# Local-attention feed-forward blocks around a causal attention layer with residuals

A Trainium2 kernel in raw Bass, and a series of changes to it. Each change is traced through the code, then its result is given.

The kernel runs `ffn_block` for `which` 0 and 1 and `causal_block`, with the activations held in `K.x` and `K.y`. Each `ffn_block` normalises, then has two layers that project to q, k and v, rotate, attend in windows of 64 over 16 tiles of 128 rows, and apply a gated MLP. `causal_block` walks 16 work items from `WORK`, issuing row-maximum units, score pairs and shared jobs in bank `MISC` on the tensor engine while the vector and scalar engines read the banks. Every engine runs its own program, and semaphore counts order them: each wait names the count that completed tiles, units, jobs or transfers must have raised. Masks enter as matmuls with an identity: in `ffn_block` the score matmuls accumulate onto them in PSUM, and in `causal_block` they accumulate onto the scores.

## The inputs

The reference program's inputs, by name, type and shape:

~~~text
L0_attn_x: float32 [1, 2048, 128]
L0_attn_W_attn: float32 [128, 384]
L0_attn_b_attn: float32 [384]
L0_attn_W_proj: float32 [128, 128]
L0_attn_b_proj: float32 [128]
L0_ffn_wqkv: float32 [2, 128, 1536]
L0_ffn_q_scale: float32 [2, 64]
L0_ffn_k_scale: float32 [2, 64]
L0_ffn_wo: float32 [2, 512, 128]
L0_ffn_ln_g: float32 [2, 128]
L0_ffn_ln_b: float32 [2, 128]
L0_ffn_w1: float32 [2, 128, 682]
L0_ffn_b1: float32 [2, 682]
L0_ffn_w2: float32 [2, 341, 128]
L0_ffn_b2: float32 [2, 128]
~~~

## The kernel

This version passes the check below. Parts that the changes do not touch are left out, as marked.

~~~python
from contextlib import ExitStack
import numpy as np
import concourse.bass as bass
from concourse import mybir
F32 = mybir.dt.float32
F32R = mybir.dt.float32r
BF16 = mybir.dt.bfloat16
ALU = mybir.AluOpType
ACT = mybir.ActivationFunctionType
AX_X = mybir.AxisListType.X
P = 128
T = 2048
C = 128
NT = T // P
LN_EPS = 1e-5
MASKED = -1.0e30
DEPTH = 2
HEADS, DH, WINDOW = 8, 64, 64
INNER = HEADS * DH
HID = int(C * 4 * 2 / 3)
CH = [(0, 128), (128, 128), (256, HID - 256)]
NC_ = len(CH)
QK_SCALE = 8.0
H2, D2 = 16, 8
SLOT = 32
NG = 4
HG = H2 // NG
NQ = T // 512
MROW = 24
def past(eng, sem, value):
    if isinstance(value, int) and value <= 0:
        return
    eng.wait_ge(sem, value)
def steps(eng, first, last):
    with eng.Fori(first // 2, last // 2) as pair:
        for slot in range(2):
            yield 2 * pair + slot, slot
# ... lines 38 to 45 left out
def ln_stats(nc, K, S, g):
    for i in range(4 * g, 4 * g + 4):
        nc.vector.bn_stats(K.st6[:, i, :], K.x[:, i, :]).then_inc(S["ln_stat"], 1)
# ... lines 49 to 60 left out
def ln_scalar(act, nc, K, S, n):
    act.wait_ge(S["ln_var"], n + 1)
    nc.scalar.activation(K.sd[:, :], K.vare[:, :], ACT.Sqrt).then_inc(S["ln_sd"], 1)
class Keep:
    def __init__(self, nc, stack):
        def sb(name, shape, dt=F32):
            return stack.enter_context(nc.sbuf_tensor(name, shape, dt))
# ... lines 68 to 76 left out
    def rstd_at(self, i):
        return self.rstd[:, :].rearrange("p (i o) -> p i o", o=1)[:, i, :]
def ffn_block(nc, K, S, dram, which):
    with ExitStack() as stack:
        def sb(name, shape, dt=F32):
            return stack.enter_context(nc.sbuf_tensor(f"{name}_{which}", shape, dt))
# ... lines 83 to 98 left out
        PARTS = ((0, 12), (12, NT))
# ... lines 100 to 120 left out
        ps = stack.enter_context(nc.psum_tensor(f"ps_{which}", [P, 8, 512], F32))
# ... lines 122 to 137 left out
        def _(sp):
            def load_qkv(l, L):
                past(sp, S["qkv"], 16 * L)
                past(sp, S["qk_out"], 16 * L)
                sp.dma_start(wqkv[:, :], dram["wqkv"][l]).then_inc(S["w_qkv"], 16)
                sp.dma_start(qks[:, 0, :], dram["q_scale"][l:l + 1, :].partition_broadcast(P)
                             .rearrange("p o d -> p (o d)")).then_inc(S["w_qkv"], 16)
                sp.dma_start(qks[:, 1, :], dram["k_scale"][l:l + 1, :].partition_broadcast(P)
                             .rearrange("p o d -> p (o d)")).then_inc(S["w_qkv"], 16)
            def load_wo(l, L):
                past(sp, S["wo_mm"], 16 * L)
                sp.dma_start(wo[:, :, :], dram["wo"][l].rearrange("(b p) n -> p b n", p=P)).then_inc(S["w_o"], 16)
            def load_mlp(l, L):
                past(sp, S["w2_mm"], 4 * L)
                past(sp, S["gelu"], 12 * L)
                past(sp, S["gate"], 12 * L)
                col = lambda ap: ap.rearrange("(p o) -> p o", o=1)
                sp.dma_start(w1[:, :], dram["w1"][l]).then_inc(S["w_mlp"], 16)
                sp.dma_start(lng[:, :], col(dram["ln_g"][l])).then_inc(S["w_mlp"], 16)
                sp.dma_start(lnb[:, :], col(dram["ln_b"][l])).then_inc(S["w_mlp"], 16)
                for c, (h0, hc) in enumerate(CH):
                    sp.dma_start(w2[0:hc, c, :], dram["w2"][l, h0:h0 + hc, :]).then_inc(S["w_mlp"], 16)
                    for half in range(2):
                        sp.dma_start(b1[0:hc, half * NC_ + c:half * NC_ + c + 1],
                                     col(dram["b1"][l, half * HID + h0:half * HID + h0 + hc])
                                     ).then_inc(S["w_mlp"], 16)
                hc = CH[-1][1]
                sp.dma_start(w2[hc:hc + 1, NC_ - 1, :], dram["b2"][l:l + 1, :]).then_inc(S["w_mlp"], 16)
            if which == 0:
                sp.dma_start(K.x[:, :, :], dram["x"].rearrange("(i p) c -> p i c", p=P)).then_inc(S["x_in"], 16)
                sp.dma_start(K.ident[:, :], dram["ident"]).then_inc(S["consts"], 16)
            load_qkv(0, DEPTH * which)
            sp.dma_start(maskf[:, :, :], dram["local_mask"]).then_inc(S["consts"], 16)
            sp.dma_start(shifts[:, :], dram["shifts"]).then_inc(S["consts"], 16)
            sp.dma_start(rc[:, :, :, :], dram["rope_c"]).then_inc(S["rope_in"], 16)
            sp.dma_start(rs[:, :, :, :, :], dram["rope_s"]).then_inc(S["rope_in"], 16)
            load_wo(0, DEPTH * which)
            load_mlp(0, DEPTH * which)
            for l in range(DEPTH):
                L = DEPTH * which + l
                sp.wait_ge(S["v_out"], 16 * (L + 1))
                if l + 1 < DEPTH:
                    load_qkv(l + 1, L + 1)
                if l == 0:
                    sp.wait_ge(S["v_ones"], 2 * (which + 1))
                for i, p in tiles(sp):
                    past(sp, S["pv"], 16 * L + i - 1)
                    sp.dma_start(vs[:, p], v[:, i + 1]).then_inc(S["v_stage"][p], 16)
                    own, before = (slice(64, P), slice(0, 64)) if p else (slice(0, 64), slice(64, P))
                    sp.dma_start(ve[own, p], v[0:64, i + 1]).then_inc(S["v_stage"][p], 16)
                    sp.dma_start(ve[before, p], v[64:P, i]).then_inc(S["v_stage"][p], 16)
                if l + 1 < DEPTH:
                    load_wo(l + 1, L + 1)
                    load_mlp(l + 1, L + 1)
            if which == 1:
                out = dram["out"].rearrange("(i p) c -> p i c", p=P)
                for g in range(NT // 4):
                    sp.wait_ge(S["x_ffn"], 4 + g + 1)
                    sp.dma_start(out[:, 4 * g:4 * g + 4], K.x[:, 4 * g:4 * g + 4]).then_inc(S["stored"], 16)
                sp.wait_ge(S["stored"], 16 * NT // 4)
        @block.gpsimd
        def _(pool):
            nc.gpsimd.memset(v[:, 1:, :, DH:], 1.0).then_inc(S["v_ones"], 1)
            nc.gpsimd.memset(v[:, 0], 0.0).then_inc(S["v_ones"], 1)
            nc.gpsimd.memset(zrow[:, :], 0.0).then_inc(S["z_set"], 1)
            for l in range(DEPTH):
                L = DEPTH * which + l
                if l == 0:
                    pool.wait_ge(S["rope_in"], 32 * (which + 1))
                for g in groups(pool):
                    pool.wait_ge(S["inv_norm"], 4 * L + g + 1)
                    for j in range(4):
                        i, p = 4 * g + j, j % 2
                        nc.gpsimd.tensor_tensor(
                            qk[:, i].rearrange("p (h d) -> p h d", d=DH),
                            qk[:, i].rearrange("p (h d) -> p h d", d=DH),
                            ss[:, i].rearrange("p (h o) -> p h o", o=1).broadcast_to((P, 2 * HEADS, DH)),
                            ALU.mult).then_inc(S["unit"], 1)
                        pool.wait_ge(S["unit"], 16 * L + i + 1)
                        past(pool, S["rot"], 16 * L + i - 1)
                        nc.gpsimd.tensor_tensor(
                            qk_view(ta[:, p]), qk_view(qk[:, i]),
                            rc[:, i].rearrange("p z (o d) -> p z o d", o=1).broadcast_to((P, 2, 16, DH // 2)),
                            ALU.mult).then_inc(S["cos_part"], 1)
                pool.wait_ge(S["rot"], 16 * (L + 1))
                nc.gpsimd.memset(hid[64:P, :, NC_ - 1, :], 1.0).then_inc(S["hid_ones"], 1)
        @block.vector
        def _(dve):
# ... lines 226 to 230 left out
            ln_vector(dve, nc, K, S, 2 * which)
            dve.wait_ge(S["consts"], 48 + 32 * which)
            if which == 0:
                nc.vector.tensor_copy(K.identb[:, :], K.ident[:, :]).then_inc(S["const_b"], 1)
            nc.vector.tensor_copy(mask[:, :, :], maskf[:, :, :]).then_inc(S["const_b"], 1)
            for l in range(DEPTH):
                L = DEPTH * which + l
                if l > 0:
                    nc.vector.memset(yT[C // 2:C, 0:1], 0.0).then_inc(S["first_zero"], 1)
                def rotate(i, p):
                    dve.wait_ge(S["cos_part"], 16 * L + i + 1)
                    past(dve, S["rot"], 16 * L + i)
                    for z in range(2):
                        half = qk[:, i, z * INNER:(z + 1) * INNER].rearrange("p (h a d) -> p h a d", a=2, d=DH // 2)
                        nc.vector.tensor_tensor(
                            tb[:, z * INNER:(z + 1) * INNER].rearrange("p (h a d) -> p h a d", a=2, d=DH // 2)[:, :, ::-1, :],
                            half,
                            rs[:, i, z].rearrange("p (o a) d -> p o a d", o=1).broadcast_to((P, HEADS, 2, DH // 2)),
                            ALU.mult).then_inc(S["sin_part"], 1)
                    dve.wait_ge(S["sin_part"], 2 * (16 * L + i) + 2)
                    past(dve, S["tq"], 16 * L + i - 1)
                    past(dve, S["tk"], 16 * L + i - 1)
                    nc.vector.tensor_tensor(qk2[:, p], ta[:, p], tb[:, :], ALU.add).then_inc(S["rot"], 1)
                def take_group(g):
                    for j in range(4):
                        i, p = 4 * g + j, j % 2
                        if isinstance(g, int) and i in (NT - 4, NT - 2):
                            rotate(j // 2, j // 2)
                        dve.wait_ge(S["squares"], 16 * L + i + 1)
                        nc.vector.tensor_reduce(ss[:, i], sq[:, p].rearrange("p (h d) -> p h d", d=DH),
                                                AX_X, ALU.add).then_inc(S["sumsq"], 1)
                        dve.wait_ge(S["qkv"], 16 * L + i + 1)
                        nc.vector.tensor_tensor(
                            qk[:, i].rearrange("p (z h d) -> p z h d", z=2, d=DH),
                            ps[:, 2 * p:2 * p + 2].rearrange("p z (h d) -> p z h d", d=DH),
                            qks[:, :, :].rearrange("p z (o d) -> p z o d", o=1).broadcast_to((P, 2, HEADS, DH)),
                            ALU.mult).then_inc(S["qk_out"], 1)
                    four = slice(4 * g, 4 * g + 4) if isinstance(g, int) else bass.ds(4 * g, 4)
                    dve.wait_ge(S["norms"], 4 * L + g + 1)
                    past(dve, S["inv_norm"], 4 * L + g)
                    nc.vector.tensor_scalar(nrm4[:, :, :], nrm[:, four], 1e-12, None,
                                            ALU.max).then_inc(S["norm_max"], 1)
                    dve.wait_ge(S["norm_max"], 4 * L + g + 1)
                    nc.vector.reciprocal(nrm4[:, :, :], nrm4[:, :, :]).then_inc(S["norm_over"], 1)
                    dve.wait_ge(S["norm_over"], 4 * L + g + 1)
                    nc.vector.tensor_scalar(ss[:, four], nrm4[:, :, :], 1.0, None, ALU.mult).then_inc(S["inv_norm"], 1)
                dve.wait_ge(S["w_qkv"], 48 * (L + 1))
                take_group(0)
                with dve.Fori(1, NT // 4 - 1) as g:
                    take_group(g)
                take_group(NT // 4 - 1)
                def soften(i, p):
                    scores = ps[:, 2:4].rearrange("p b (h k) -> p (b h) k", k=P)
                    dve.wait_ge(S["scores"], 16 * L + i + 1)
                    nc.vector.tensor_reduce(mx[:, p], scores, AX_X, ALU.max).then_inc(S["row_max"], 1)
                    dve.wait_ge(S["row_max"], 16 * L + i + 1)
                    past(dve, S["ptr"], 16 * L + i - 1)
                    nc.vector.tensor_tensor(
                        prob[:, p], scores,
                        mx[:, p].rearrange("p (h o) -> p h o", o=1).broadcast_to((P, HEADS, P)),
                        ALU.subtract).then_inc(S["less_max"], 1)
                def normalize(i, p):
                    dve.wait_ge(S["pv"], 16 * L + i + 1)
                    nc.vector.reciprocal(
                        rsum[:, p].rearrange("p (b h o) -> p b h o", b=2, o=1),
                        o_bank(ps)[:, :, :, DH:]).then_inc(S["row_sum"], 1)
                    dve.wait_ge(S["row_sum"], 16 * L + i + 1)
                    past(dve, S["otr"], 16 * L + i)
                    nc.vector.tensor_tensor(
                        ot[:, :].rearrange("p (b h d) -> p b h d", b=2, d=DH), o_bank(ps)[:, :, :, 0:DH],
                        rsum[:, p].rearrange("p (b h o) -> p b h o", b=2, o=1).broadcast_to((P, 2, 4, DH)),
                        ALU.mult).then_inc(S["o_norm"], 1)
                def add_attn(i):
                    dve.wait_ge(S["wo_mm"], 16 * L + i + 1)
                    nc.vector.tensor_tensor(K.y[:, i], K.y[:, i], ps[:, 0, 0:C], ALU.add).then_inc(S["y_attn"], 1)
                def half_stats(i):
                    dve.wait_ge(S["y_attn"], 16 * L + i + 1)
                    for z in range(2):
                        nc.vector.bn_stats(st[:, z, z, i, :], K.y[:, i, z * C // 2:(z + 1) * C // 2]
                                           ).then_inc(S["h_stat"], 1)
                def step(i, p):
                    if not isinstance(i, int) or i < NT:
                        soften(i, p)
                    if not isinstance(i, int) or 2 <= i:
                        add_attn(i - 2)
                    if not isinstance(i, int) or i + 2 < NT:
                        rotate(i + 2, p)
                    if not isinstance(i, int) or 1 <= i <= NT:
                        normalize(i - 1, 1 - p)
                    if not isinstance(i, int) or 2 <= i:
                        half_stats(i - 2)
                for i in range(2):
                    step(i, i)
                for i, p in steps(dve, 2, NT - 2):
                    step(i, p)
                for i in range(NT - 2, NT):
                    step(i, i % 2)
                def half_aggregate(k):
                    a, b = PARTS[k]
                    n = 6 * (b - a)
                    dve.wait_ge(S["exchanged"], 2 * L + k + 1)
                    for out, c0 in ((st[:, 0, 1, a:b], 0), (st[:, 1, 0, a:b], n)):
                        nc.vector.tensor_copy(out, ps[:, 2 + 2 * k, c0:c0 + n].rearrange("p (i s) -> p i s", s=6)
                                              ).then_inc(S["st_in"], 1)
                    if k == 0:
                        dve.wait_ge(S["z_set"], which + 1)
                        dve.wait_ge(S["st_in"], 5 * L + 2)
                        nc.vector.bn_stats(st[0:1, 0, 1, 0, :], zrow[:, 0:C // 2]).then_inc(S["st_in"], 1)
# ... lines 339 to 343 left out
                    nc.vector.tensor_scalar(vareh[:, :, a:b], mvh[:, :, a:b, 1], LN_EPS, None,
                                            ALU.add).then_inc(S["h_var"], 1)
                def half_rstd(k):
                    a, b = PARTS[k]
# ... lines 348 to 358 left out
                def add_mlp(g):
                    dve.wait_ge(S["w2_mm"], 4 * L + g + 1)
                    yg = K.y[:, 4 * g:4 * g + 4].rearrange("p i c -> p (i c)")
                    nc.vector.tensor_tensor(yg, yg, ps[:, 4 + g % 2, :], ALU.add).then_inc(S["y_mlp"], 1)
                    if l == DEPTH - 1:
                        xg = K.x[:, 4 * g:4 * g + 4].rearrange("p i c -> p (i c)")
                        dve.wait_ge(S["y_mlp"], 4 * L + g + 1)
                        nc.vector.scalar_tensor_tensor(out=xg, in0=yg, scalar=0.5, in1=xg,
                                                       op0=ALU.mult, op1=ALU.add).then_inc(S["x_ffn"], 1)
                        if which == 0:
                            dve.wait_ge(S["x_ffn"], g + 1)
# ... lines 370 to 377 left out
                nc.vector.tensor_scalar(zn[:, :], zrow[:, :], mvh[0:1, 0, 0, 0:1], rstdh[0:1, 0, 0:1],
                                        ALU.subtract, ALU.mult).then_inc(S["h_first"], 1)
                add_attn(NT - 1)
                half_stats(NT - 1)
# ... lines 382 to 385 left out
                for g in range(NT // 4):
# ... lines 387 to 389 left out
                    for c, (_, hc) in enumerate(CH):
                        u = NC_ * g + c
                        dve.wait_ge(S["gelu"], 12 * L + u + 1)
                        nc.vector.scalar_tensor_tensor(
                            out=hid[0:hc, g % 2, c, :], in0=ps[0:hc, 2 * (u % 2), :], scalar=b1[0:hc, c:c + 1],
                            in1=gel[0:hc, u % 2, :], op0=ALU.add, op1=ALU.mult).then_inc(S["gate"], 1)
                    if g >= 1:
                        add_mlp(g - 1)
                add_mlp(NT // 4 - 1)
        @block.scalar
        def _(act):
            ln_scalar(act, nc, K, S, 2 * which)
            for l in range(DEPTH):
                L = DEPTH * which + l
# ... lines 404 to 408 left out
                def out_qkv(g):
# ... lines 410 to 419 left out
                    nc.scalar.activation(nrm[:, four], ss[:, four], ACT.Sqrt).then_inc(S["norms"], 1)
                act.wait_ge(S["v_ones"], 2 * (which + 1))
                out_y(0)
                out_y(1)
# ... lines 424 to 428 left out
                def out_turned(i, p, z):
                    act.wait_ge(S["tq" if z == 0 else "tk"], 16 * L + i + 1)
                    past(act, S["scores"], 16 * L + i)
                    nc.scalar.copy(kt[:, :, p, :] if z else qt[:, p], ps[:, z].rearrange("p (c t) -> p c t", t=P)
                                   ).then_inc(S["qt" if z == 0 else "kt"], 1)
                def out_pt(i, p):
                    act.wait_ge(S["ptr"], 16 * L + i + 1)
# ... lines 436 to 444 left out
                def step(i, p):
                    if not isinstance(i, int) or 2 <= i:
                        out_ot(i - 2)
                    if not isinstance(i, int) or 1 <= i <= NT:
                        out_pt(i - 1, 1 - p)
                    if not isinstance(i, int) or i + 1 < NT:
                        out_turned(i + 1, 1 - p, 1)
                    if not isinstance(i, int) or i < NT:
                        exps(i, p)
                    if not isinstance(i, int) or i + 1 < NT:
                        out_turned(i + 1, 1 - p, 0)
# ... lines 456 to 480 left out
                act.wait_ge(S["h_first_tp"], L + 1)
                nc.scalar.activation(hT[64:P, 0:1], ps[64:P, 5, 0:1], ACT.Identity,
                                     bias=lnb[64:P, :], scale=lng[64:P, :]).then_inc(S["hT_first"], 1)
                half_root(1)
                for g in range(NT // 4):
                    if g + 1 < NT // 4:
                        out_ht(g + 1)
                    for c, (_, hc) in enumerate(CH):
                        u = NC_ * g + c
                        act.wait_ge(S["w1_mm"], 12 * L + u + 1)
                        past(act, S["gate"], 12 * L + u - 1)
                        nc.scalar.activation(gel[0:hc, u % 2, :], ps[0:hc, 2 * (u % 2) + 1, :], ACT.Gelu,
                                             bias=b1[0:hc, NC_ + c:NC_ + c + 1]).then_inc(S["gelu"], 1)
        @block.tensor
        def _(pe):
            if which == 0:
                pe.wait_ge(S["consts"], 48)
            for l in range(DEPTH):
                L = DEPTH * which + l
                def turn(L, g):
                    if L % DEPTH == 0:
                        pe.wait_ge(S["ln_y"], 32 * which + 4 * (g + 1))
                    else:
                        pe.wait_ge(S["y_mlp"], 4 * (L - 1) + g + 1)
                        pe.wait_ge(S["hT"], 8 * L)
                    past(pe, S["ht"], 8 * L + 2 * (g - 1))
                    for j in range(4):
                        mm = nc.tensor.transpose(ps[:, 6 + g % 2, j * P:(j + 1) * P], K.y[:, 4 * g + j], K.ident[:, :])
                    mm.then_inc(S["tp"], 1)
                def project(i):
                    p = i % 2
                    pe.wait_ge(S["ht"], 8 * L + 2 * (i // 4 + 1))
# ... lines 513 to 523 left out
                else:
                    pe.wait_ge(S["y_mlp"], 4 * L)
                pe.wait_ge(S["w_qkv"], 48 * (L + 1))
                pe.wait_ge(S["first_zero"], L + 1)
                for i in range(NT):
# ... lines 529 to 532 left out
                def turn_k(i, p):
                    pe.wait_ge(S["rot"], 16 * L + i + 1)
                    past(pe, S["kt"], 16 * L + i)
                    for b in range(4):
                        mm = nc.tensor.transpose(ps[:, 1, b * P:(b + 1) * P],
                                                 qk2[:, p, (4 + b) * P:(5 + b) * P], K.ident[:, :])
                    mm.then_inc(S["tk"], 1)
                def turn_q(i, p):
                    past(pe, S["qt"], 16 * L + i)
                    past(pe, S["y_attn"], 16 * L + i - 2)
                    for b in range(4):
                        mm = nc.tensor.transpose(ps[:, 0, b * P:(b + 1) * P], qk2[:, p, b * P:(b + 1) * P],
                                                 K.ident[:, :])
                    mm.then_inc(S["tq"], 1)
                def score(i, p):
                    pe.wait_ge(S["kt"], 16 * L + i + 1)
                    pe.wait_ge(S["qt"], 16 * L + i + 1)
                    past(pe, S["less_max"], 16 * L + i)
                    variant = (1 if p else 2) if not isinstance(i, int) or i else 0
                    for b in range(2):
                        nc.tensor.matmul(
                            ps[:, 2 + b].rearrange("p (h k) -> p h k", k=P), K.identb[:, :],
                            mask[:, variant].rearrange("p (o k) -> p o k", o=1).broadcast_to((P, 4, P)),
                            start=True, stop=False, skip_group_check=True)
                    for h in range(HEADS):
                        r, b = DH * (h % 2), h // 2
                        out = ps[:, 2 + h % 2, b * P:(b + 1) * P]
                        windows = kt[r:r + DH, b].rearrange("p s (w t) -> p (s w) t", w=2)
                        nc.tensor.matmul(out[0:64, :].rearrange("p (w t) -> p w t", w=2), qt[r:r + DH, p, b, 0:64],
                                         windows[:, 1:3] if p else windows[:, 0:4:3],
                                         start=False, stop=True, skip_group_check=True)
                        mm = nc.tensor.matmul(out[64:P, :], qt[r:r + DH, p, b, 64:P], kt[r:r + DH, b, p, :],
                                              start=False, stop=True, skip_group_check=True)
                    mm.then_inc(S["scores"], 1)
                def turn_p(i, p):
                    pe.wait_ge(S["exps"], 16 * L + i + 1)
                    past(pe, S["pt"], 16 * L + i)
                    for h in range(HEADS):
                        mm = nc.tensor.transpose(ps[:, 4 + h // 4, (h % 4) * P:(h % 4 + 1) * P],
# ... lines 572 to 585 left out
                def turn_o(i, q_out):
                    pe.wait_ge(S["o_norm"], 16 * L + i + 1)
                    pe.wait_ge(S["qt"], q_out)
                    for b in range(4):
                        mm = nc.tensor.transpose(ps[:, 0, b * P:(b + 1) * P], ot[:, b * P:(b + 1) * P], K.ident[:, :])
                    mm.then_inc(S["otr"], 1)
# ... lines 592 to 614 left out
                pe.wait_ge(S["w_o"], 16 * (L + 1))
                pe.wait_ge(S["const_b"], 2 + which)
                pe.wait_ge(S["qk_out"], 16 * L + NT - 1)
                pe.wait_ge(S["squares"], 16 * L + NT - 1)
# ... lines 619 to 702 left out
CHUNKS = (0, 2, 3, 1)
WORK = [(c, g) for c in CHUNKS for g in range(NG)]
def key_steps(n):
    return 4 * (WORK[n][0] + 1)
# ... lines 707 to 709 left out
MAX_BASE = [sum(len(max_units(m)) for m in range(n)) for n in range(len(WORK) + 1)]
KEY_BASE = [sum(key_steps(m) for m in range(n)) for n in range(len(WORK) + 1)]
KEY_STEPS = [(n, kt) for n in range(len(WORK)) for kt in range(key_steps(n))]
# ... lines 713 to 733 left out
MAX_UNITS = [(n, *unit) for n in range(len(WORK)) for unit in max_units(n)]
MAX_AT, MISC_AT = lay_out()
MISC_ORDER = ([("qm", 0), ("qm", 1), ("q", 0)] + [job for job in MISC_AT if job]
              + [("acc", len(WORK) - 1), ("ot", NQ - 1), ("proj", NQ - 1)])
def causal_block(nc, K, S, dram):
    with ExitStack() as stack:
        def sb(name, shape, dt=F32):
            return stack.enter_context(nc.sbuf_tensor(f"c_{name}", shape, dt))
# ... lines 742 to 770 left out
        ps = stack.enter_context(nc.psum_tensor("c_ps", [P, 8, 512], F32))
        MX, ACC, MISC = 4, 6, 7
# ... lines 773 to 777 left out
        def _(sp):
            sp.dma_start(watt[:, :], dram["W_attn"]).then_inc(S["c_in"], 16)
            sp.dma_start(wproj[:, :], dram["W_proj"]).then_inc(S["c_in"], 16)
            sp.dma_start(batt[:, :], dram["b_attn"].partition_broadcast(P)).then_inc(S["c_in"], 16)
            sp.dma_start(bproj[:, :], dram["b_proj"].partition_broadcast(P)).then_inc(S["c_in"], 16)
            sp.dma_start(cmf[:, :, :], dram["causal_mask"]).then_inc(S["c_in"], 16)
            sp.dma_start(own[:, :], dram["own"]).then_inc(S["c_in"], 16)
            sp.dma_start(r2c[:, :, :], dram["rope2_c"]).then_inc(S["c_in"], 16)
            sp.dma_start(r2s[:, :, :, :], dram["rope2_s"]).then_inc(S["c_in"], 16)
        @block.gpsimd
        def _(pool):
            nc.gpsimd.memset(qs[:, :, :, MROW:], 0.0).then_inc(S["c_zero"], 1)
            nc.gpsimd.memset(ks[:, :, :, MROW:MROW + 2], 1.0).then_inc(S["c_zero"], 1)
            nc.gpsimd.memset(ks[:, :, :, MROW + 2:], 0.0).then_inc(S["c_zero"], 1)
            nc.gpsimd.memset(vv[:, :, :, D2:D2 + 1], 1.0).then_inc(S["c_zero"], 1)
            nc.gpsimd.memset(vv[:, :, :, D2 + 1:], 0.0).then_inc(S["c_zero"], 1)
            pool.wait_ge(S["c_in"], 16 * 8)
            pool.wait_ge(S["ln_y"], 32)
            for g in range(NT // 4):
                pool.wait_ge(S["c_sin"], 2 * (g + 1))
                qk = raw[:, g % 2, :, 0:2 * C].rearrange("p i (m d) -> p i m d", d=4)
                nc.gpsimd.tensor_tensor(
                    qk, qk, r2c[:, 4 * g:4 * g + 4].rearrange("p i (o d) -> p i o d", o=1).broadcast_to((P, 4, 64, 4)),
                    ALU.mult).then_inc(S["c_cos"], 1)
            nc.gpsimd.tensor_tensor(
                K.x[:, :, :], K.x[:, :, :],
                bproj[:, :].rearrange("p (o c) -> p o c", o=1).broadcast_to((P, NT, C)), ALU.add).then_inc(S["c_xb"], 1)
        @block.vector
        def _(dve):
# ... lines 807 to 809 left out
            def biased(g):
# ... lines 811 to 813 left out
                nc.vector.tensor_tensor(
                    raw[:, g % 2], ps[:, b:b + 2].rearrange("p b (i n) -> p (b i) n", n=2 * C),
                    batt[:, 0:2 * C].rearrange("p (o n) -> p o n", o=1).broadcast_to((P, 4, 2 * C)),
                    ALU.add).then_inc(S["c_biased"], 1)
                bv = batt[:, 2 * C:].rearrange("p (o h d) -> p o h d", o=1, d=D2)
                nc.vector.tensor_tensor(
                    vv[:, 4 * g:4 * g + 4, :, 0:D2], slots(ps[:, b + 2].rearrange("p (i n) -> p i n", n=C)),
                    bv.broadcast_to((P, 4, H2, D2)), ALU.add).then_inc(S["c_v"], 1)
            def sine(g):
                dve.wait_ge(S["c_biased"], g + 1)
                past(dve, S["c_rot"], g)
                for a in range(2):
                    halves = raw[:, g % 2, :, 0:2 * C].rearrange("p i (h a d) -> p i h a d", a=2, d=4)
                    nc.vector.tensor_tensor(
                        cb[:, :, :].rearrange("p i (h a d) -> p i h a d", a=2, d=4)[:, :, :, a],
                        halves[:, :, :, 1 - a],
                        r2s[:, 4 * g:4 * g + 4, a].rearrange("p i (o d) -> p i o d", o=1).broadcast_to((P, 4, 32, 4)),
                        ALU.mult).then_inc(S["c_sin"], 1)
            def parts(g):
                dve.wait_ge(S["c_cos"], g + 1)
                qk = raw[:, g % 2, :, 0:2 * C]
                dve.wait_ge(S["c_sin"], 2 * (g + 1))
                nc.vector.tensor_tensor(qk, qk, cb[:, :, :], ALU.add).then_inc(S["c_rot"], 1)
                dve.wait_ge(S["c_rot"], g + 1)
                past(dve, S["c_qs"], 2 * g)
                nc.vector.tensor_copy(hi[:, :, :], qk).then_inc(S["c_hi"], 1)
                dve.wait_ge(S["c_hi"], g + 1)
                for z, out in ((0, qs[:, 4 * g:4 * g + 4, :, 16:24]), (1, ks[:, 4 * g:4 * g + 4, :, 8:16])):
# ... lines 842 to 850 left out
            def finish_max(n):
                c, g = WORK[n]
                dve.wait_ge(S["c_max"], MAX_BASE[n + 1])
                past(dve, S["c_neg"], n)
                nc.vector.tensor_reduce(m16[:, :], mparts[:, n % 2, :, 0:c + 1], AX_X, ALU.max).then_inc(S["c_mfin"], 1)
                dve.wait_ge(S["c_mfin"], n + 1)
                past(dve, S["c_mlo"], n)
                nc.vector.tensor_scalar(neg[:, :], m16[:, :], -1.0, None, ALU.mult).then_inc(S["c_neg"], 1)
                dve.wait_ge(S["c_neg"], n + 1)
                nc.vector.tensor_copy(neghi[:, :], neg[:, :]).then_inc(S["c_neghi"], 1)
                dve.wait_ge(S["c_neghi"], n + 1)
                dve.wait_ge(S["c_qm_tp"], n + 1)
                high = neghi[:, :].bitcast(F32).rearrange("p (j h) -> p j h", h=HG)
                nc.vector.tensor_copy(qs[:, 4 * c:4 * c + 4, HG * g:HG * (g + 1), MROW], high).then_inc(S["c_mrow"], 1)
                nc.vector.tensor_tensor(qs[:, 4 * c:4 * c + 4, HG * g:HG * (g + 1), MROW + 1],
                                        neg[:, :].rearrange("p (j h) -> p j h", h=HG), high,
                                        ALU.subtract).then_inc(S["c_mlo"], 1)
            def take_out(n):
                dve.wait_ge(S["c_pv"], KEY_BASE[n + 1])
                past(dve, S["c_acc_tp"], n)
                nc.vector.tensor_copy(acc[:, :], ps[:, ACC, :]).then_inc(S["c_acc"], 1)
            def finish_out(n):
                c, g = WORK[n]
                dve.wait_ge(S["c_acc_tp"], n + 1)
                past(dve, S["c_o"], n)
                by_head = ps[:, MISC].rearrange("p (j h d) -> p j h d", j=4, d=SLOT)
                nc.vector.reciprocal(rsum[:, :, :], by_head[:, :, :, D2]).then_inc(S["c_rsum"], 1)
                dve.wait_ge(S["c_rsum"], n + 1)
                nc.vector.tensor_tensor(
                    o[:, 4 * c:4 * c + 4, 32 * g:32 * (g + 1)].rearrange("p j (h d) -> p j h d", d=D2),
                    by_head[:, :, :, 0:D2],
                    rsum[:, :, :].rearrange("p j (h o) -> p j h o", o=1).broadcast_to((P, 4, HG, D2)),
                    ALU.mult).then_inc(S["c_o"], 1)
            def unit_max(unit):
                n, j, h, part = MAX_UNITS[unit]
                width = 512 if part < WORK[n][0] else P * (j + 1)
                dve.wait_ge(S["c_mx"], unit + 1)
                past(dve, S["c_mfin"], n - 1)
                nc.vector.tensor_reduce(mparts[:, n % 2, HG * j + h, part:part + 1],
                                        ps[:, MX + unit % 2, 0:width], AX_X, ALU.max).then_inc(S["c_max"], 1)
                if unit + 1 == MAX_BASE[n + 1]:
                    finish_max(n)
            def add_chunk(m):
                c = CHUNKS[m]
                dve.wait_ge(S["c_xb"], 1)
                dve.wait_ge(S["c_proj"], m + 1)
                xc = K.x[:, 4 * c:4 * c + 4].rearrange("p i c -> p (i c)")
                nc.vector.tensor_tensor(xc, xc, ps[:, MISC], ALU.add).then_inc(S["x_attn"], 1)
                dve.wait_ge(S["x_attn"], m + 1)
                ln_stats(nc, K, S, c)
            for unit in range(MAX_BASE[1]):
                unit_max(unit)
            for s, (n, kt) in enumerate(KEY_STEPS):
                for unit in MAX_AT[s]:
                    unit_max(unit)
                if n >= 1 and kt == 0:
                    take_out(n - 1)
                if n >= 1 and kt == 1:
                    finish_out(n - 1)
                if MISC_AT[s] and MISC_AT[s][0] == "proj":
                    add_chunk(MISC_AT[s][1])
            take_out(len(WORK) - 1)
            finish_out(len(WORK) - 1)
            add_chunk(NQ - 1)
        @block.scalar
        def _(act):
            ln_scalar(act, nc, K, S, 1)
            def out_turned(t):
                act.wait_ge(S["c_tp"], t + 1)
                if t < 4:
                    past(act, S["c_qkv"], t - 1)
                    out = yT[t % 2]
                else:
                    out = kT[:, t % 4, 512 * (t // 4 - 1):512 * (t // 4)]
                nc.scalar.copy(out, ps[:, 6 + t % 2]).then_inc(S["c_turned"], 1)
            def high_parts(g):
                four = slice(4 * g, 4 * g + 4)
                act.wait_ge(S["c_hi"], g + 1)
                high = hi[:, :, :].bitcast(F32)
# ... lines 930 to 967 left out
            def out_ot(m):
                act.wait_ge(S["c_ot_tp"], m + 1)
                past(act, S["c_proj"], m)
                nc.scalar.copy(oT[:, :], ps[:, MISC]).then_inc(S["c_ot"], 1)
            def spread_job(s, heads):
                if MISC_AT[s] and MISC_AT[s][0] == "ot" and heads[0] == 0:
# ... lines 974 to 988 left out
        def _(pe):
            def group(ap, t, g):
                return ap[:, t, HG * g:HG * (g + 1)].rearrange("p h s -> p (h s)")
            def turn_next(t):
# ... lines 993 to 995 left out
                else:
                    pe.wait_ge(S["c_ks"], 2 * (t // 4))
                    pe.wait_ge(S["c_lo"], 8 if t == 15 else 2 * (t // 4))
                    pe.wait_ge(S["c_zero"], 5)
                for j in range(4):
# ... lines 1001 to 1026 left out
            def misc_free(kind, n):
                k = MISC_ORDER.index((kind, n))
                if k:
# ... lines 1030 to 1034 left out
                    elif before == "proj":
                        pe.wait_ge(S["x_attn"], m + 1)
                    elif before == "q":
                        pe.wait_ge(S["c_q"], HG * (m + 1))
                    else:
                        pe.wait_ge(S["c_qm"], HG * (m + 1))
            def turn_queries(kind, n):
                c, g = WORK[n]
                misc_free(kind, n)
                if kind == "q":
                    pe.wait_ge(S["c_mrow"], n + 1)
                    pe.wait_ge(S["c_mlo"], n + 1)
                for j in range(4):
                    mm = nc.tensor.transpose(ps[:, MISC, P * j:P * (j + 1)], group(qs, 4 * c + j, g), K.ident[:, :])
                mm.then_inc(S["c_q_tp" if kind == "q" else "c_qm_tp"], 1)
            def max_unit(unit):
                n, j, h, part = MAX_UNITS[unit]
                c, g = WORK[n]
                if unit == MAX_BASE[n]:
                    pe.wait_ge(S["c_qm"], HG * (n + 1))
                last = part == c
                width = P * (j + 1) if last else 512
                past(pe, S["c_max"], unit - 1)
                out = ps[:, MX + unit % 2, :]
                mm = nc.tensor.matmul(out[:, 0:width], qmT[:, n % 2, h, P * j:P * (j + 1)],
                                      kT[:, g, 512 * part:512 * part + width], start=True, stop=True)
                if last:
                    mm = nc.tensor.matmul(out[:, width - P:width], K.identb[:, :], cmask[:, 0, :],
                                          start=False, stop=True, skip_group_check=True)
                mm.then_inc(S["c_mx"], 1)
            def score_pair(n, kt, pair):
                c, g = WORK[n]
                unit = 2 * (KEY_BASE[n] + kt) + pair
                off = P * max(0, kt - 4 * c)
                past(pe, S["c_exp"], unit - 1)
                for a in range(2):
                    out = ps[:, 2 * (unit % 2) + a, :]
                    mm = nc.tensor.matmul(out[:, off:], kT[:, g, P * kt:P * (kt + 1)], qT[:, n % 2, 2 * pair + a, off:],
                                          start=True, stop=True)
                    if kt >= 4 * c:
                        mm = nc.tensor.matmul(out[:, off:off + P], K.identb[:, :], cmask[:, 1, :],
                                              start=False, stop=True, skip_group_check=True)
                mm.then_inc(S["c_st"], 1)
# ... lines 1078 to 1089 left out
            def turn_acc(n):
                misc_free("acc", n)
                pe.wait_ge(S["c_acc"], n + 1)
                for j in range(4):
                    mm = nc.tensor.transpose(ps[:, MISC, P * j:P * (j + 1)], acc[:, P * j:P * (j + 1)], K.ident[:, :])
                mm.then_inc(S["c_acc_tp"], 1)
# ... lines 1096 to 1101 left out
            def project_out(m):
                misc_free("proj", m)
                for j in range(4):
                    mm = nc.tensor.matmul(ps[:, MISC, P * j:P * (j + 1)], oT[:, P * j:P * (j + 1)],
                                          wproj[:, :], start=True, stop=True)
                mm.then_inc(S["c_proj"], 1)
            turn_queries("qm", 0)
            turn_queries("qm", 1)
            for unit in range(MAX_BASE[1]):
                max_unit(unit)
            turn_queries("q", 0)
            for s, (n, kt) in enumerate(KEY_STEPS):
                lots = [MAX_AT[s][len(MAX_AT[s]) * q // 4:len(MAX_AT[s]) * (q + 1) // 4] for q in range(4)]
                for unit in lots[0]:
                    max_unit(unit)
                if kt == 0:
                    pe.wait_ge(S["c_q"], HG * (n + 1))
                score_pair(n, kt, 0)
                if MISC_AT[s] and MISC_AT[s][0] == "acc":
                    turn_acc(MISC_AT[s][1])
                elif MISC_AT[s] and MISC_AT[s][0] == "ot":
                    turn_out(MISC_AT[s][1])
                elif MISC_AT[s] and MISC_AT[s][0] == "proj":
                    project_out(MISC_AT[s][1])
                elif MISC_AT[s]:
                    turn_queries(*MISC_AT[s])
                for unit in lots[1]:
                    max_unit(unit)
                score_pair(n, kt, 1)
                for unit in lots[2]:
                    max_unit(unit)
                if s >= 1:
                    weigh(*KEY_STEPS[s - 1])
                for unit in lots[3]:
                    max_unit(unit)
            weigh(*KEY_STEPS[-1])
            turn_acc(len(WORK) - 1)
            turn_out(NQ - 1)
            project_out(NQ - 1)
def build(nc, dram):
    with ExitStack() as stack:
        K = Keep(nc, stack)
        S = {name: stack.enter_context(nc.semaphore(name)) for name in SEMS.split()}
        S["v_stage"] = [stack.enter_context(nc.semaphore(f"v_stage{p}")) for p in range(2)]
# ... lines 1146 to 1148 left out
SEMS = """first_zero x_in consts rope_in const_b x_attn x_ffn stored
# ... lines 1150 to 1187 left out
_INS = {"x": "L0_attn_x", "W_attn": "L0_attn_W_attn", "b_attn": "L0_attn_b_attn", "W_proj": "L0_attn_W_proj",
# ... lines 1189 to 1191 left out
def kernel(**inputs):
# ... lines 1193 to 1198 left out
    for name, a in {**given, **constants()}.items():
        arrays[f"in_{name}"] = a
        dram[name] = nc.dram_tensor(f"in_{name}", a.shape, mybir.dt.from_np(a.dtype), kind="ExternalInput").ap()
    dram["out"] = nc.dram_tensor("out_0", (T, C), F32, kind="ExternalOutput").ap()
# ... lines 1203 to 1206 left out
~~~

## The check

Each version is built for the chip and then run in the instruction-level simulator with its race detector on. The run must end, and the outputs must be finite and agree with the reference within bounds. A version can fail by a data race (a PSUM bank conflict among them), a semaphore race, a deadlock, NaN or inf, wrong values, a read of memory that it has not written, or a refusal by the build. The simulator fills memory that was never written with NaN and refuses most reads of bytes that still belong to an earlier tile.

## Change 1, to the kernel above

~~~diff
--- before.py
+++ after.py
@@ -890,14 +890,6 @@
                                         ps[:, MX + unit % 2, 0:width], AX_X, ALU.max).then_inc(S["c_max"], 1)
                 if unit + 1 == MAX_BASE[n + 1]:
                     finish_max(n)
-            def add_chunk(m):
-                c = CHUNKS[m]
-                dve.wait_ge(S["c_xb"], 1)
-                dve.wait_ge(S["c_proj"], m + 1)
-                xc = K.x[:, 4 * c:4 * c + 4].rearrange("p i c -> p (i c)")
-                nc.vector.tensor_tensor(xc, xc, ps[:, MISC], ALU.add).then_inc(S["x_attn"], 1)
-                dve.wait_ge(S["x_attn"], m + 1)
-                ln_stats(nc, K, S, c)
             for unit in range(MAX_BASE[1]):
                 unit_max(unit)
             for s, (n, kt) in enumerate(KEY_STEPS):
@@ -907,11 +899,15 @@
                     take_out(n - 1)
                 if n >= 1 and kt == 1:
                     finish_out(n - 1)
-                if MISC_AT[s] and MISC_AT[s][0] == "proj":
-                    add_chunk(MISC_AT[s][1])
             take_out(len(WORK) - 1)
             finish_out(len(WORK) - 1)
-            add_chunk(NQ - 1)
+            dve.wait_ge(S["c_xb"], 1)
+            for b in range(4):
+                dve.wait_ge(S["c_proj"], b + 1)
+                xb = K.x[:, 4 * b:4 * b + 4].rearrange("p i c -> p (i c)")
+                nc.vector.tensor_tensor(xb, xb, ps[:, 2 + b % 2, :], ALU.add).then_inc(S["x_attn"], 1)
+                dve.wait_ge(S["x_attn"], b + 1)
+                ln_stats(nc, K, S, b)
         @block.scalar
         def _(act):
             ln_scalar(act, nc, K, S, 1)
~~~

The change removes `add_chunk` and adds the projections to `K.x` in one loop after the last `finish_out`, reading `ps[:, 2 + b % 2, :]` in ascending chunk order. Two things are to be checked: whether the bank read after each `c_proj` wait holds the projection of the chunk it is added to, and whether every `x_attn` wait in `misc_free` can be met with the additions placed there.

`project_out` writes `ps[:, MISC]`, bank 7. The new loop reads `ps[:, 2 + b % 2, :]`, banks 2 and 3, which `score_pair` fills through `2 * (unit % 2) + a`. `c_proj` counts jobs in the order `CHUNKS = (0, 2, 3, 1)`, yet the loop adds to chunks 0, 1, 2, 3. Both are wrong values, but they matter only once the loop is reached.

`x_attn` now rises only in that loop, behind every `unit_max` and behind `take_out(len(WORK) - 1)`, which waits for `c_pv` at 4 · (4 + 12 + 16 + 8) = 160. On the tensor engine, the job that follows `("proj", 0)` in `MISC_ORDER` calls `misc_free`, whose branch `before == "proj"` waits for `x_attn` at 1. The list ends in `("proj", NQ - 1)`, so such a job exists.

The tensor engine stands there with `x_attn` at 0. The `max_unit` and `weigh` calls behind the job are never issued, so `c_mx` and `c_pv` stop. The vector engine stands in `unit_max` on `c_mx`, ahead of its first addition. Each waits for the other: deadlock.

Verdict: it deadlocks.

Result: the version deadlocked.

~~~text
DeadlockException: Deadlock detected!
simulate(): machine quiescent with 42 timeline(s) still parked — deadlock:
  core 0 I-11492: parked on SemWait { wait: SyncWait { sync_type: semaphore, id: 97, ant_name: Some("barrier_Pool_Activation_PE_DVE_SP_release"), wait_mode: sem_ge_imm, wait_value: Some(1), wait_reg: None }, receive_overhead_ns: 0 }
  core 0 I-11494: parked on SemWait { wait: SyncWait { sync_type: semaphore, id: 96, ant_name: Some("barrier_Pool_Activation_PE_DVE_SP_gather"), wait_mode: sem_ge_imm, wait_value: Some(4), wait_reg: None }, receive_overhead_ns: 8 }
  core 0 I-4405: parked on SemWait { wait: SyncWait { sync_type: semaphore, id: 187, ant_name: Some("c_mx"), wait_mode: sem_ge_imm, wait_value: Some(164), wait_reg: None }, receive_overhead_ns: 11 }
[cut]
~~~

## Change 2, to the kernel above

~~~diff
--- before.py
+++ after.py
@@ -319,6 +319,8 @@
                         normalize(i - 1, 1 - p)
                     if not isinstance(i, int) or 2 <= i:
                         half_stats(i - 2)
+                rotate(0, 0)
+                rotate(1, 1)
                 for i in range(2):
                     step(i, i)
                 for i, p in steps(dve, 2, NT - 2):
@@ -493,8 +495,7 @@
                                              bias=b1[0:hc, NC_ + c:NC_ + c + 1]).then_inc(S["gelu"], 1)
         @block.tensor
         def _(pe):
-            if which == 0:
-                pe.wait_ge(S["consts"], 48)
+            pe.wait_ge(S["const_b"], 2 + which)
             for l in range(DEPTH):
                 L = DEPTH * which + l
                 def turn(L, g):
~~~

The change calls `rotate(0, 0)` and `rotate(1, 1)` before the vector engine's attention steps and makes the tensor engine begin each block with a wait on `const_b` instead of `consts`. Two things are to be checked: whether `const_b` can reach `2 + which` before any tensor-engine work of the block, and whether tiles 0 and 1 are rotated, and `rot` counted, once per layer.

`const_b` gets one count from the `K.identb` copy in block 0 and one from the `mask` copy in each block: 2, then 3, which is `2 + which`. Both copies stand before the vector engine's layer loop, behind `consts` at 48 or 80, which the DMAs of `ident`, `maskf` and `shifts` supply. The tensor engine's first `turn` waits for `ln_y`, so the layer norm lies upstream of its work. This wait can be met.

`take_group` calls `rotate(j // 2, j // 2)` when `i in (NT - 4, NT - 2)`, so `rotate(0, 0)` runs at tile 12 and `rotate(1, 1)` at tile 14. The new calls rotate both tiles again. After the first `rotate(0, 0)`, `rot` is 1, and GpSimd's tile 2, gated by `past(pool, S["rot"], 16 * L + i - 1)` = 1, writes `ta[:, 0]`. The repeated call waits for `cos_part` at 1 and `sin_part` at 2, both already met, and its add reads `ta[:, 0]`. Nothing orders that read against tile 2's write: a data race on `ta`.

`rot` would also run two counts ahead, but the surplus starts only when this add completes.

Verdict: it fails with a data race.

Result: the version failed with a data race.

~~~text
RaceCondition: Single-core race (core 0)
READ(ta_0) without proper synchronization with prior op WRITE(ta_0) which is Pool instruction #14, but this READ is only synchronized with Pool instructions through #12.
Prior Instruction I-231 :  PL TensorTensor wait:S[rot]>=1 out=[dt.float32@ta_0_set:[[2048, 128], [1, 1024]]] in=[dt.float32@qk_0_set+2048:[[16384, 128], [1, 1024]], dt.float32@rc_0_set+128:[[1024, 128], [32, 2], [0, 16], [1, 32]]] op=AluOpType.mult  update:S[cos_part]++1
Current Instruction I-699 : DVE TensorTensor wait:S[sin_part]>=2 out=[dt.float32@qk2_0_set:[[2048, 128], [1, 1024]]] in=[dt.float32@ta_0_set:[[2048, 128], [1, 1024]], dt.float32@tb_0_set:[[1024, 128], [1, 1024]]] op=AluOpType.add  update:S[rot]++1
~~~

## Change 3, to the kernel above

This one passes the check and is taken as given; later changes start from it.

~~~diff
--- before.py
+++ after.py
@@ -545,15 +545,17 @@
                                                  K.ident[:, :])
                     mm.then_inc(S["tq"], 1)
                 def score(i, p):
-                    pe.wait_ge(S["kt"], 16 * L + i + 1)
-                    pe.wait_ge(S["qt"], 16 * L + i + 1)
                     past(pe, S["less_max"], 16 * L + i)
                     variant = (1 if p else 2) if not isinstance(i, int) or i else 0
-                    for b in range(2):
+                    for b, n in ((0, 4), (1, 3), (1, 1)):
+                        if n == 1:
+                            pe.wait_ge(S["kt"], 16 * L + i + 1)
+                            pe.wait_ge(S["qt"], 16 * L + i + 1)
+                        h0 = 3 if n == 1 else 0
                         nc.tensor.matmul(
-                            ps[:, 2 + b].rearrange("p (h k) -> p h k", k=P), K.identb[:, :],
-                            mask[:, variant].rearrange("p (o k) -> p o k", o=1).broadcast_to((P, 4, P)),
-                            start=True, stop=False, skip_group_check=True)
+                            ps[:, 2 + b, h0 * P:(h0 + n) * P].rearrange("p (h k) -> p h k", k=P), K.identb[:, :],
+                            mask[:, variant].rearrange("p (o k) -> p o k", o=1).broadcast_to((P, n, P)),
+                            start=(h0 == 0), stop=False, skip_group_check=True)
                     for h in range(HEADS):
                         r, b = DH * (h % 2), h // 2
                         out = ps[:, 2 + h % 2, b * P:(b + 1) * P]
@@ -1117,6 +1119,9 @@
                 if kt == 0:
                     pe.wait_ge(S["c_q"], HG * (n + 1))
                 score_pair(n, kt, 0)
+                for unit in lots[1]:
+                    max_unit(unit)
+                score_pair(n, kt, 1)
                 if MISC_AT[s] and MISC_AT[s][0] == "acc":
                     turn_acc(MISC_AT[s][1])
                 elif MISC_AT[s] and MISC_AT[s][0] == "ot":
@@ -1125,9 +1130,6 @@
                     project_out(MISC_AT[s][1])
                 elif MISC_AT[s]:
                     turn_queries(*MISC_AT[s])
-                for unit in lots[1]:
-                    max_unit(unit)
-                score_pair(n, kt, 1)
                 for unit in lots[2]:
                     max_unit(unit)
                 if s >= 1:
~~~

## Change 4, on top of change 3

~~~diff
--- before.py
+++ after.py
@@ -892,14 +892,6 @@
                                         ps[:, MX + unit % 2, 0:width], AX_X, ALU.max).then_inc(S["c_max"], 1)
                 if unit + 1 == MAX_BASE[n + 1]:
                     finish_max(n)
-            def add_chunk(m):
-                c = CHUNKS[m]
-                dve.wait_ge(S["c_xb"], 1)
-                dve.wait_ge(S["c_proj"], m + 1)
-                xc = K.x[:, 4 * c:4 * c + 4].rearrange("p i c -> p (i c)")
-                nc.vector.tensor_tensor(xc, xc, ps[:, MISC], ALU.add).then_inc(S["x_attn"], 1)
-                dve.wait_ge(S["x_attn"], m + 1)
-                ln_stats(nc, K, S, c)
             for unit in range(MAX_BASE[1]):
                 unit_max(unit)
             for s, (n, kt) in enumerate(KEY_STEPS):
@@ -909,11 +901,15 @@
                     take_out(n - 1)
                 if n >= 1 and kt == 1:
                     finish_out(n - 1)
-                if MISC_AT[s] and MISC_AT[s][0] == "proj":
-                    add_chunk(MISC_AT[s][1])
             take_out(len(WORK) - 1)
             finish_out(len(WORK) - 1)
-            add_chunk(NQ - 1)
+            dve.wait_ge(S["c_xb"], 1)
+            for b in range(4):
+                dve.wait_ge(S["c_proj"], b + 1)
+                xb = K.x[:, 4 * b:4 * b + 4].rearrange("p i c -> p (i c)")
+                nc.vector.tensor_tensor(xb, xb, ps[:, 2 + b % 2, :], ALU.add).then_inc(S["x_attn"], 1)
+                dve.wait_ge(S["x_attn"], b + 1)
+                ln_stats(nc, K, S, b)
         @block.scalar
         def _(act):
             ln_scalar(act, nc, K, S, 1)
@@ -1119,9 +1115,6 @@
                 if kt == 0:
                     pe.wait_ge(S["c_q"], HG * (n + 1))
                 score_pair(n, kt, 0)
-                for unit in lots[1]:
-                    max_unit(unit)
-                score_pair(n, kt, 1)
                 if MISC_AT[s] and MISC_AT[s][0] == "acc":
                     turn_acc(MISC_AT[s][1])
                 elif MISC_AT[s] and MISC_AT[s][0] == "ot":
@@ -1130,6 +1123,9 @@
                     project_out(MISC_AT[s][1])
                 elif MISC_AT[s]:
                     turn_queries(*MISC_AT[s])
+                for unit in lots[1]:
+                    max_unit(unit)
+                score_pair(n, kt, 1)
                 for unit in lots[2]:
                     max_unit(unit)
                 if s >= 1:
~~~

The change moves the vector engine's projection additions from `add_chunk` into one final loop reading `ps[:, 2 + b % 2, :]`, and puts the `MISC` job back before `lots[1]` and the second `score_pair`. Two things are to be checked: whether the tensor engine can pass each `x_attn` wait in `misc_free` before that loop starts, and whether the banks the loop reads hold the projections for its chunk order.

In the version it starts from, the vector engine adds each projection but the last in the step where `MISC_AT[s][0] == "proj"`. Here the increment of `x_attn` stands only in the last loop, after all 160 entries of `KEY_STEPS`, `take_out(len(WORK) - 1)` and `finish_out(len(WORK) - 1)`. The job after `("proj", 0)` in `MISC_ORDER` passes through `misc_free`, where `before == "proj"` asks for `x_attn` at 1. It is 0, so the tensor engine stops there.

Behind that job stand the step's remaining `max_unit` calls, its second `score_pair` and every later step. `c_mx` therefore stops rising, and the vector engine waits for it in `unit_max`. The loop that would raise `x_attn` comes after that wait, so the circle closes in a deadlock. Putting the job back before `lots[1]` does not alter who raises `x_attn`.

The loop holds a second fault, never reached: `project_out` writes bank 7 and the loop reads banks 2 and 3, score banks of `score_pair`. Its chunks run 0, 1, 2, 3 against projections in the order 0, 2, 3, 1.

Verdict: it deadlocks.

Result: the version deadlocked.

~~~text
DeadlockException: Deadlock detected!
simulate(): machine quiescent with 42 timeline(s) still parked — deadlock:
  core 0 I-11504: parked on SemWait { wait: SyncWait { sync_type: semaphore, id: 97, ant_name: Some("barrier_Pool_Activation_PE_DVE_SP_release"), wait_mode: sem_ge_imm, wait_value: Some(1), wait_reg: None }, receive_overhead_ns: 0 }
  core 0 I-11506: parked on SemWait { wait: SyncWait { sync_type: semaphore, id: 96, ant_name: Some("barrier_Pool_Activation_PE_DVE_SP_gather"), wait_mode: sem_ge_imm, wait_value: Some(4), wait_reg: None }, receive_overhead_ns: 8 }
  core 0 I-4417: parked on SemWait { wait: SyncWait { sync_type: semaphore, id: 187, ant_name: Some("c_mx"), wait_mode: sem_ge_imm, wait_value: Some(164), wait_reg: None }, receive_overhead_ns: 11 }
[cut]
~~~
